# A change to a kernel

A Trainium2 kernel in raw Bass for eight cores. Each change is traced through the code before it is run; then its result is given, and at the end why.

## The inputs

From the reference program:

~~~python
kernel_name = 'mk_seq_preln_d1_jaxref_4096_ecf172'
def setup_inputs(seed: int = 0):
    np.random.seed(seed)
    _w = jnp.asarray
    def _L0_attn_setup():
        import jax, jax.numpy as jnp
        import numpy as np
        B, S, D_IN = (2, 2048, 4096)
        D_OUT, N_HEADS, N_KV = (4096, 32, 8)
        HEAD_DIM = D_OUT // N_HEADS
        GROUP = N_HEADS // N_KV
        CTX = 4096
        ROPE_BASE = 10000.0
        def precompute_rope(head_dim, theta_base, context_length):
            inv_freq = 1.0 / theta_base ** (jnp.arange(0, head_dim, 2, dtype=jnp.float32) / head_dim)
            pos = jnp.arange(context_length, dtype=jnp.float32)
            angles = pos[:, None] * inv_freq[None, :]
            angles = jnp.concatenate([angles, angles], axis=1)
            return (jnp.cos(angles), jnp.sin(angles))
        def compute_rope(x, cos, sin):
            s, hd = (x.shape[2], x.shape[3])
            x1, x2 = (x[..., :hd // 2], x[..., hd // 2:])
            rotated = jnp.concatenate([-x2, x1], axis=-1)
            c = cos[:s][None, None]
            si = sin[:s][None, None]
            return x * c + rotated * si
        key = jax.random.key(seed)
        kx, kq, kk, kv, ko = jax.random.split(key, 5)
        scale = 0.02
        x = jax.random.normal(kx, (B, S, D_IN), dtype=jnp.float32)
        Wq = jax.random.normal(kq, (D_IN, D_OUT), dtype=jnp.float32) * scale
        Wk = jax.random.normal(kk, (D_IN, N_KV * HEAD_DIM), dtype=jnp.float32) * scale
        Wv = jax.random.normal(kv, (D_IN, N_KV * HEAD_DIM), dtype=jnp.float32) * scale
        Wo = jax.random.normal(ko, (D_OUT, D_OUT), dtype=jnp.float32) * scale
        cos, sin = precompute_rope(HEAD_DIM, ROPE_BASE, CTX)
        return {'x': x, 'Wq': Wq, 'Wk': Wk, 'Wv': Wv, 'Wo': Wo, 'cos': cos, 'sin': sin}
    _L0_attn_in = _L0_attn_setup()
    def _L0_ffn_setup():
        import jax, jax.numpy as jnp
        import numpy as np
        key = jax.random.key(seed)
        k = jax.random.split(key, 6)
        x = jax.random.normal(k[0], (4, 2048, 4096), jnp.float32)
        W = jax.random.normal(k[1], (4096, 4096), jnp.float32) * 0.02
        bias = jax.random.normal(k[2], (4096,), jnp.float32) * 0.02
        A = jax.random.normal(k[3], (16, 16, 4096), jnp.float32) * 0.02
        Bf = jax.random.normal(k[4], (16, 4096, 16), jnp.float32) * 0.02
        coeffs = jax.random.uniform(k[5], (16,), jnp.float32)
        scales = jnp.full((16,), 0.5, jnp.float32)
        return {'x': x, 'W': W, 'bias': bias, 'A': A, 'Bf': Bf, 'coeffs': coeffs, 'scales': scales}
    _L0_ffn_in = _L0_ffn_setup()
    _d = {
        "L0_attn_x": _L0_attn_in["x"],
        "L0_attn_Wq": _L0_attn_in["Wq"],
        "L0_attn_Wk": _L0_attn_in["Wk"],
        "L0_attn_Wv": _L0_attn_in["Wv"],
        "L0_attn_Wo": _L0_attn_in["Wo"],
        "L0_attn_cos": _L0_attn_in["cos"],
        "L0_attn_sin": _L0_attn_in["sin"],
        "L0_ffn_W": _L0_ffn_in["W"],
        "L0_ffn_bias": _L0_ffn_in["bias"],
        "L0_ffn_A": _L0_ffn_in["A"],
        "L0_ffn_Bf": _L0_ffn_in["Bf"],
        "L0_ffn_coeffs": _L0_ffn_in["coeffs"],
        "L0_ffn_scales": _L0_ffn_in["scales"],
    }
    _x0 = _d["L0_attn_x"]
    _d["L0_attn_x"] = jax.random.normal(jax.random.fold_in(jax.random.key(seed), 1), (8, 2048, 4096), dtype=_x0.dtype)
    del _x0
    return _d
~~~

## The kernel

This version passes the check below. Parts that the changes do not touch are left out, as marked.

~~~python
import math
from contextlib import ExitStack
import numpy as np
import ml_dtypes
import concourse.bass as bass
import concourse.mybir as mybir
from concourse.bass_utils import run_bass_kernel_spmd
F32 = mybir.dt.float32
BF16 = mybir.dt.bfloat16
AF = mybir.ActivationFunctionType
ALU = mybir.AluOpType
AX = mybir.AxisListType
# ... lines 13 to 22 left out
TINY = 1.0e-18
WO, LORA, FFN, NT = 48, 80, 82, 114
NU = 2 * NT
SEM_NAMES = (
# ... lines 27 to 33 stand in the diff
)
def unit_order(H):
    if H == 0:
        head = [(0, 0), (1, 0), (2, 0), (0, 1), (1, 1), (2, 1)]
# ... lines 38 to 41 left out
ROPE = {u: i for i, u in enumerate(u for u in USEQ if u[1] < WO and u[1] % 6 != 1)}
ROPE_UNITS = list(ROPE)
VNUM = {u: i for i, u in enumerate(u for u in USEQ if u[1] < WO and u[1] % 6 == 1)}
# ... lines 45 to 47 left out
class Step:
    def __init__(self, H, h, j, pieces, diag, first, final):
        self.H, self.h, self.j = H, h, j
        self.pieces, self.diag, self.first, self.final = pieces, diag, first, final
        self.unit = 64 * H + 2 * h + j
# ... lines 53 to 69 stand in the diff
        if t != WO:
            out += [(t, b, kc) for kc in range(NKC)]
        elif b == 0:
            out += [(t, 0, kc) for kc in range(28)] + [(t, 1, kc) for kc in range(28)]
            out += [(t, 0, kc) for kc in range(28, 32)] + [(t, 1, kc) for kc in range(28, 32)]
    return out
def score_places(H):
    base = 0 if H == 0 else STEP_END[63]
    at = {}
    for h in range(NH):
        g, i = divmod(h, 4)
        if g < 7:
            p0, span = (6 * g + 4) * 64 + 96 * i, 96
        elif i < 2:
            p0, span = (46 + i) * 64, 64
        else:
            p0, span = 48 * 64 + 22 * (i - 2), 22
        n0 = STEP_END[64 * H + 2 * h - 1] if 64 * H + h > 0 else 0
        cnt = STEP_END[64 * H + 2 * h + 1] - n0
        for k in range(cnt):
            at.setdefault(p0 + (2 * k + 1) * span // (2 * cnt), []).append(n0 + k)
    return at
class Plan:
    def __init__(self):
# ... lines 94 to 99 stand in the diff
        self.hk_at = {}
        self.wait_hk = {}
        self.ln_first()
        for H in (0, 1):
            self.half(H)
        for lst in (self.vec, self.act, self.pool, self.sync):
            lst.sort(key=lambda e: e[:2])
    def put(self, lst, t, *what):
        self.n += 1
        lst.append((t, self.n, what))
    def later(self, t, *what):
        self.n += 1
        self.pend.append((t, self.n, what))
        self.pend.sort()
    def ln_tile(self, i, t0):
        for p in range(4):
            self.put(self.vec, t0 + 1.3 * p, "lnst", i, p)
        self.put(self.act, t0 + 5.3, "lnr", i)
        if i >= 8:
            self.put(self.vec, t0 + 6.6, "lnm", i)
        for p in range(4):
            if i < 8:
                self.put(self.vec, t0 + 5.9 + 0.1 * p, "lnx", i, p)
            else:
                self.put(self.act, t0 + 7.0 + 1.2 * p, "lnx", i, p)
        self.later(t0 + 8.5 if i < 8 else t0 + 14.0, "lntr", i, 0)
        self.later(t0 + 10.2 if i < 8 else t0 + 15.2, "lntr", i, 1)
    def ln_first(self):
        for i in range(8):
            if i >= 4:
                self.put(self.sync, 9.0 * (i - 3) + 9.0, "xld", i)
            self.ln_tile(i, 9.0 * (i + 1))
        self.put(self.vec, 50.0, "sneg", 0)
        self.later(100.0, "wexp")
    def emit(self, H, pos, what):
        kind = what[0]
        self.after[H].setdefault(pos, []).append(what)
        t = self.t
        if kind == "score":
            n = what[1]
            st = STEPS[n]
            self.slots.append(what)
            self.t = t = t + 0.216 * sum(512 - q for _, _, q in st.pieces) / 512
# ... lines 143 to 167 stand in the diff
                self.put(self.vec, t + 0.35, "mkr", H, g)
                self.put(self.act, t + 1.5, "hk", H, g)
                self.hk_at[H, g] = t + 1.5
                for unit, g2 in self.wait_hk.pop((H, g), []):
                    self.put(self.act, t + 1.6, "eb", unit, g2)
                    self.put(self.vec, t + 2.5, "nb", unit)
            elif m >= 2:
                unit = 64 * H + 2 * (4 * g + m - 2) + b
                if (H, g) in self.hk_at:
                    t = max(t, self.hk_at[H, g])
                    self.put(self.act, t + 1.6, "eb", unit, g)
                    self.put(self.vec, t + 2.5, "nb", unit)
# ... lines 180 to 186 stand in the diff
            self.slots.append(what)
            self.t = t = t + 1.2
            self.put(self.act, t + 0.2, "lcopy", what[1], what[2])
            if what[1:] == (15, 1):
                self.put(self.sync, t + 1.0, "cs", 1)
                self.put(self.vec, t + 9.0, "sneg", 1)
        elif kind == "stat":
            self.slots.append(what)
            self.t = t = t + 1.8
            self.put(self.act, t + 0.2, "smn", what[1])
            self.put(self.vec, t + 1.1, "sv", what[1])
            self.put(self.act, t + 2.6, "srr", what[1])
        elif kind == "ssum":
            self.slots.append(what)
# ... lines 201 to 207 stand in the diff
        t = self.t
        if H == 0 and LORA <= tile + 1 < NT:
            self.put(self.vec, t + 2.6, "fold", tile + 1, b)
            if b == 1:
                self.later(t + 8.0, "ssum", tile + 1)
    def unit_end(self, H, tile, b):
        t, pl = self.t, self.put
        u = (H, tile, b)
        if u in ROPE:
            k = ROPE[u]
            pl(self.vec, t + 0.1, "rope1", k)
            pl(self.vec, t + 2.2, "rope2", k)
            pl(self.act, t + 3.2, "sq", k)
            self.later(t + 5.0, "norm", k)
            if H == 0 and tile % 6 == 0 and b == 1:
                pl(self.sync, t + 4.0, "kspill", tile // 6)
        elif u in VNUM:
            pl(self.vec, t + 0.1, "vev", VNUM[u])
            self.later(t + 1.6, "vtr", VNUM[u])
            if H == 0 and b == 1:
                pl(self.sync, t + 4.0, "vspill", tile // 6)
        elif tile < LORA:
            i = 64 * H + 2 * (tile - WO) + b
            pl(self.vec, t + 0.1, "xp", i)
            pl(self.vec, t + 0.9, "ax", i)
            pl(self.act, t + 0.9, "xb", i)
            pl(self.act, t + 1.5, "wsq", i)
            pl(self.vec, t + 2.3, "aq", i)
            pl(self.sync, t + 0.9, "xst", i)
            if 2 * (tile - WO) + b < 60:
                pl(self.sync, t + 1.0, "xl", i + 4)
            if tile == LORA - 1:
                self.later(t + 3.6, "stat", 2 * H + b)
# ... lines 241 to 247 left out
        elif tile < FFN:
            pl(self.vec, t + 0.1, "xa", H, tile - LORA, b)
        else:
            i = 64 * H + 2 * (tile - FFN) + b
            pl(self.vec, t + 0.1, "ffn", i)
# ... lines 253 to 261 left out
    def ln_second(self, t):
        self.put(self.sync, t + 2.5, "xld", 8)
        for i in range(8, 16):
            t0 = t + 24.0 + 56.0 * (i - 8)
            self.ln_tile(i, t0)
            if i < 15:
                self.put(self.sync, t0 + 12.5, "xld", i + 1)
            else:
                self.put(self.sync, t0 + 12.5, "kl", 0)
                self.put(self.sync, t0 + 12.6, "kl", 1)
    def ready(self, H, pos):
        while self.pend and self.pend[0][0] <= self.t:
            self.emit(H, pos, self.pend.pop(0)[2])
    def until(self, H, pos, what):
        done = None
        while done != what:
            t, _, done = self.pend.pop(0)
            self.t = max(self.t, t)
            self.emit(H, pos, done)
    def half(self, H):
        places = score_places(H)
        av = []
        for pos, (tile, b, kc) in enumerate(dense_order(H)):
            if H == 0 and kc == 0 and (tile, b) == (0, 0):
                self.until(H, -1, ("lntr", 3, 1))
            if H == 0 and kc == 0 and (tile, b) == (0, 1):
                self.until(H, pos - 1, ("lntr", 7, 1))
            if kc == 0:
                self.unit_begin(H, tile, b)
            self.t += 0.216
            if kc == NKC - 1:
                if tile >= FFN:
                    self.t += 0.432
                self.unit_end(H, tile, b)
            for n in places.get(pos, ()):
                self.emit(H, pos, ("score", n))
                av.append(n)
                if len(av) > 2:
                    self.emit(H, pos, ("av", av.pop(0)))
            if places and pos > max(places) and av and (pos - max(places)) % 2 == 0:
# ... lines 302 to 313 stand in the diff
        self.x_b = ap(nc.dram_tensor("x_b", [32, 4, 128, 512], F32, kind="ExternalInput"))
        self.wt = ap(nc.dram_tensor("wt", [NT, 128, D], F32, kind="ExternalInput"))
        self.bft = ap(nc.dram_tensor("bft", [32, 128, 256], F32, kind="ExternalInput"))
        self.cosT = ap(nc.dram_tensor("cosT", [HD, S], F32, kind="ExternalInput"))
# ... lines 318 to 328 left out
        st = ExitStack()
        E = st.enter_context
        sb = lambda name, shape, dt: E(nc.sbuf_tensor(name, shape, dt))
        self.RA = sb("RA", [128, 32768], BF16)
        self.RB = sb("RB", [128, 32768], BF16)
        self.KV = sb("KV", [128, 2, 4096], BF16)
        self.WS = sb("WS", [128, 3, NKC, 128], BF16)
# ... lines 336 to 346 stand in the diff
        self.TRI = sb("TRI", [128, 2, 128], BF16)
        self.STAB = sb("STAB", [128, 34], F32)
        self.BIAS = sb("BIAS", [128, 32], F32)
        self.ONE1 = sb("ONE1", [128, 1], F32)
        self.EPSC = sb("EPSC", [128, 1], F32)
        self.WEXP = sb("WEXP", [128, 2], F32)
# ... lines 353 to 375 left out
        st.close()
    def ln_arena(self, H):
        return self.RA if H == 0 else self.RB
    def ctx_arena(self, H):
        return self.RB if H == 0 else self.RA
    def col(self, region, kc, b):
        return region[:, kc * 1024 + b * 512:kc * 1024 + (b + 1) * 512]
    def pbank(self, u):
        return self.PS[:, (u % 2) * 512:(u % 2 + 1) * 512]
    def slot(self, what):
        i = SLOT_OF[what] % 2
        return self.PS[:, 1024 * (i + 1):1024 * (i + 2)]
    def obank(self):
        return self.PS[:, 3072:3584]
    def dbank(self):
        return self.PS[:, 3584:4096]
# ... lines 392 to 394 left out
        q = (self.X1 if H == 0 else self.X0)[:, :].bitcast(BF16)
        return q[:, (h % 4) * 1024:(h % 4 + 1) * 1024]
    def kfm(self, g):
        return self.KV[:, g % 2, 0:2048]
# ... lines 399 to 405 stand in the diff
        return self.KV[:, :, :].rearrange("p a b -> p (a b)").bitcast(F32)
    def xnorm(self, i):
        if i < 8:
            return self.KV[:, 1, :]
# ... lines 410 to 412 left out
    def wsq(self):
        return self.SQ[:, :, :].rearrange("p a b -> p (a b)").bitcast(F32)
    def acc(self, H, which, b):
        return self.trig(H)[:, which * 1024 + b * 512:which * 1024 + (b + 1) * 512]
    def xa(self, ec, b):
        return self.ER[:, ec * 1024 + b * 512:ec * 1024 + (b + 1) * 512]
    def bfw(self, d, ec):
        o = 2048 + (d % 2) * 256 + ec * 128
        return self.ER[:, o:o + 128]
    def stmp(self):
        return self.ER[:, 2560:2816].bitcast(F32)
    def sync_program(self, sp):
# ... lines 425 to 428 left out
        em = self.RC[0:16, 0, 0:256]
        sp.dma_start(em, self.emat).then_inc(s["csm"], 16)
        sp.dma_start(self.CS16[:, 0:1], self.coef).then_inc(s["csm"], 16)
        sp.dma_start(self.CS16[:, 1:2], self.scal).then_inc(s["csm"], 16)
        sp.dma_start(self.BIAS[:, :], self.bias2d).then_inc(s["csm"], 16)
        for _, _, (kind, *a) in PLAN.sync:
# ... lines 435 to 454 left out
    def sync_x(self, sp, i):
# ... lines 456 to 459 left out
        else:
            if i == 8:
                sp.wait_ge(s["pf"], USEQ[0, LORA - 1, 1] + 1)
                sp.wait_ge(s["ks0"], 32 * 4)
                sp.wait_ge(s["ks1"], 32 * 4)
# ... lines 465 to 479 left out
    def sync_v_out(self, sp, g):
        s = self.s
        sp.wait_ge(s["vc"], 2 * g + 2)
        sp.dma_start(self.v_sp[g], self.KV[:, g % 2, 2048:3072]).then_inc(s["ks%d" % (g % 2)], 16)
    def sync_kv_in(self, sp, g):
# ... lines 485 to 487 left out
        if g >= 2:
            sp.wait_ge(s["av"], STEP_END[64 + 8 * (g - 2) + 7])
        sp.dma_start(self.kfm(g)[:, 0:1024], self.k_sp[g]).then_inc(s["kl%d" % (g % 2)], 16)
        sp.dma_start(self.KV[:, g % 2, 2048:3072], self.v_sp[g]).then_inc(s["kl%d" % (g % 2)], 16)
    def sync_residual(self, sp, i):
        s = self.s
        H, r = divmod(i, 64)
        if r < 4:
            sp.wait_ge(s["av"], STEP_END[64 * H + 55])
            if H == 0:
                sp.wait_ge(s["ks0"], 32 * 4)
        else:
            sp.wait_ge(s["pf"], USEQ[H, WO + (r - 4) // 2, r % 2] + 1)
        sp.dma_start(self.xin(i), self.x_b[r // 2, 2 * H + r % 2]).then_inc(s["xl%d" % (i % 4)], 16)
    def sync_xprime_out(self, sp, i):
        s = self.s
        H, r = divmod(i, 64)
        sp.wait_ge(s["pf"], USEQ[H, WO + r // 2, r % 2] + 1)
        sp.dma_start(self.xprime[r // 2, 2 * H + r % 2], self.TT[:, i % 2, :]).then_inc(s["xs%d" % (i % 2)], 16)
    def sync_xprime_in(self, sp, i):
        s = self.s
        H, r = divmod(i, 64)
        if r < 2:
            sp.wait_ge(s["xs%d" % r], 16 * 32 * (H + 1))
            sp.wait_ge(s["cx"], 64 * (H + 1))
        else:
            sp.wait_ge(s["ot"], i - 1)
        sp.dma_start(self.RC[:, i % 2, :], self.xprime[r // 2, 2 * H + r % 2]).then_inc(s["xf%d" % (i % 2)], 16)
    def sync_out(self, sp, i):
        s = self.s
        H, r = divmod(i, 64)
        sp.wait_ge(s["ot"], i + 1)
        sp.dma_start(self.out_b[r // 2, 2 * H + r % 2], self.TT[:, i % 2, :]).then_inc(s["out%d" % (i % 2)], 16)
    def gpsimd_program(self, po):
# ... lines 522 to 529 left out
        for _, _, (kind, *a) in PLAN.pool:
# ... lines 531 to 536 left out
    def pool_weights(self, po, w):
        s = self.s
        if w >= 3:
            H, t = divmod(w - 3, NT)
            po.wait_ge(s["ud"], USEQ[H, t, 1] + 1)
            if H == 0 and t >= LORA:
                po.wait_ge(s["fold"], 2 * (t - LORA) + 2)
        dst = self.WS[:, w % 3, :, :].rearrange("p k c -> p (k c)")
        po.dma_start(dst, self.wt[w % NT]).then_inc(s["w%d" % (w % 3)], 16)
    def pool_lora(self, po, i):
        s = self.s
        H, d = divmod(i, 32)
        if d >= 2:
            po.wait_ge(s["ud"], USEQ[H, FFN + d - 2, 1] + 1)
        else:
            po.wait_ge(s["cx"], 64 * (H + 1))
        o = 2048 + (d % 2) * 256
        po.dma_start(self.ER[:, o:o + 256], self.bft[d]).then_inc(s["bf%d" % (d % 2)], 16)
    def pool_mask(self, po, n):
        s = self.s
        if DIAG[n] == 0:
            po.wait_ge(s["ctri"], 16)
        gap = STEPS[n].diag
        e = self.estep(n)[:, 0:2 * gap].rearrange("p (r c) -> p r c", r=2)[:, :, 0:128]
        po.wait_ge(s["ex"], n + 1)
        po.tensor_tensor(e, e, self.TRI[:, :, :], ALU.mult).then_inc(s["mk"], 1)
    def tensor_program(self, pe):
        s = self.s
        pe.wait_ge(s["cid"], 16)
        for H in (0, 1):
            self.tensor_between(pe, H, -1)
            for pos, (t, b, kc) in enumerate(dense_order(H)):
                self.tensor_dense(pe, H, t, b, kc)
                self.tensor_between(pe, H, pos)
    def tensor_between(self, pe, H, pos):
        for kind, *a in PLAN.after[H].get(pos, ()):
            if kind == "score":
# ... lines 574 to 579 stand in the diff
                self.tensor_v(pe, *a)
            elif kind == "lntr":
                self.tensor_ln(pe, *a)
            elif kind == "stat":
                self.tensor_stat(pe, *a)
            elif kind == "ssum":
# ... lines 586 to 588 left out
    def tensor_dense(self, pe, H, t, b, kc):
        s = self.s
        u, w = USEQ[H, t, b], NT * H + t
        if kc == 0:
# ... lines 593 to 595 left out
            if t == 0:
                pe.wait_ge(s["lc"], 8 * (b + 1) if H == 0 else 32)
            if t == FFN:
                pe.wait_ge(s["xa"], 4 * H + 3 + b)
        if t == WO:
            pe.wait_ge(s["cx"], 64 * H + 2 * kc + b + 1)
        if t == LORA:
            pe.wait_ge(s["xb"], 64 * H + 2 * kc + b + 1)
        src = self.ctx_arena(H) if WO <= t < LORA else self.ln_arena(H)
        out = self.pbank(u)
        mm = pe.matmul(out, self.WS[:, w % 3, kc, :], self.col(src, kc, b),
                       start=(kc == 0), stop=(kc == NKC - 1 and t < FFN))
        if kc == NKC - 1:
            if t >= FFN:
                d = t - FFN
                pe.wait_ge(s["bf%d" % (d % 2)], 16 * (16 * H + d // 2 + 1))
                pe.matmul(out, self.bfw(d, 0), self.xa(0, b), start=False, stop=False)
                mm = pe.matmul(out, self.bfw(d, 1), self.xa(1, b), start=False, stop=True)
            mm.then_inc(s["ud"], 1)
    def slot_free(self, pe, what):
        s = self.s
        n = SLOT_OF[what] - 2
        if n < 0:
            return
# ... lines 620 to 636 stand in the diff
        H, h, j, g = st.H, st.h, st.j, st.h // 4
        if st.first:
            pe.wait_ge(s["qk"], max(ROPE[H, q_tile(h), j], ROPE[H, 6 * g, j]) + 1)
            if H == 1 and h % 4 == 0 and j == 0:
                pe.wait_ge(s["kl%d" % (g % 2)], 32 * (g // 2 + 1))
        self.slot_free(pe, ("score", n))
        ps, q, k = self.slot(("score", n)), self.qhead(H, h), self.kfm(g)
        for kt, c, q0 in st.pieces:
            mm = pe.matmul(ps[:, c:c + 512 - q0], k[:, kt * 128:(kt + 1) * 128],
                           q[:, j * 512 + q0:(j + 1) * 512], start=True, stop=True)
        mm.then_inc(s["sc"], 1)
    def tensor_av(self, pe, n):
        s, st = self.s, STEPS[n]
        H, h, j, g = st.H, st.h, st.j, st.h // 4
        if st.first:
# ... lines 652 to 658 stand in the diff
            pe.wait_ge(s["ex"], n + 1)
        e = self.estep(n)
# ... lines 661 to 682 stand in the diff
        mm.then_inc(s["vt"], 1)
    def tensor_ln(self, pe, i, part):
        s = self.s
        pe.wait_ge(s["xn"], 4 * i + 2 * part + 2)
        self.slot_free(pe, ("lntr", i, part))
        ps, xn = self.slot(("lntr", i, part)).bitcast(BF16), self.xnorm(i)
        for k in range(16):
            c = (16 * part + k) * 128
            mm = pe.transpose(ps[:, k * 128:(k + 1) * 128], xn[:, c:c + 128], self.IDB[:, :])
        mm.then_inc(s["lt"], 1)
    def tensor_stat(self, pe, i):
        s = self.s
        H, b = divmod(i, 2)
        pe.wait_ge(s["aq"], 64 * H + 63 + b)
        self.slot_free(pe, ("stat", i))
        ps = self.slot(("stat", i))
        pe.matmul(ps[:, 0:512], self.ONESD[:, :], self.acc(H, 0, b), start=True, stop=True)
        pe.matmul(ps[:, 512:1024], self.ONESD[:, :], self.acc(H, 1, b),
                  start=True, stop=True).then_inc(s["st"], 1)
    def tensor_wsum(self, pe, t):
        s = self.s
        pe.wait_ge(s["fold"], 2 * (t - LORA) + 2)
        self.slot_free(pe, ("ssum", t))
        pe.matmul(self.slot(("ssum", t))[:, 0:1], self.stmp(), self.ONE1[:, :],
                  start=True, stop=True).then_inc(s["ss"], 1)
# ... lines 708 to 715 stand in the diff
        s = self.s
        ve.memset(self.ONES2[:, :], 1.0).then_inc(s["cm"], 1)
        ve.memset(self.ONESD[:, :], 1.0 / D).then_inc(s["cm"], 1)
        ve.memset(self.ONE1[:, :], 1.0).then_inc(s["cm"], 1)
        ve.memset(self.EPSC[:, :], EPS).then_inc(s["cm"], 1)
        for _, _, (kind, *a) in PLAN.vec:
# ... lines 722 to 734 left out
                self.vector_v(ve, *a)
            elif kind == "nmax":
                self.vector_norm_max(ve, *a)
            elif kind == "mkr":
# ... lines 739 to 746 stand in the diff
                self.vector_xprime(ve, *a)
            elif kind == "ax":
                self.vector_sum_x(ve, *a)
            elif kind == "aq":
                self.vector_sum_sq(ve, *a)
            elif kind == "sv":
# ... lines 753 to 755 left out
            elif kind == "xa":
# ... lines 757 to 797 left out
    def vector_rope_products(self, ve, k):
        s = self.s
        H, t, b = ROPE_UNITS[k]
        u = USEQ[H, t, b]
        ps = self.pbank(u)
# ... lines 803 to 805 left out
        t1, t2 = self.TT[:, 0, :], self.TT[:, 1, :]
# ... lines 807 to 814 left out
        ve.tensor_mul(t1, ps, cos)
        ve.tensor_mul(t2[0:64, :], ps[64:128, :], sin[0:64, :])
        ve.tensor_mul(t2[64:128, :], ps[0:64, :], sin[64:128, :]).then_inc(s["pf"], 1)
    def vector_rope_sum(self, ve, k):
        s = self.s
        H, t, b = ROPE_UNITS[k]
        g, m = divmod(t, 6)
        if m == 0:
            dst = self.kfm(g)[:, H * 1024 + b * 512:H * 1024 + (b + 1) * 512]
            if b == 0 and g >= 2:
                ve.wait_ge(s["av"], STEP_END[64 * H + 8 * (g - 2) + 7])
# ... lines 826 to 829 left out
        else:
            h = 4 * g + m - 2
            dst = self.qhead(H, h)[:, b * 512:(b + 1) * 512]
            if b == 0 and h >= 4:
                ve.wait_ge(s["sc"], STEP_END[64 * H + 2 * (h - 4) + 1])
        ve.wait_ge(s["pf"], USEQ[H, t, b] + 1)
        ve.tensor_add(dst, self.TT[:, 0, :], self.TT[:, 1, :]).then_inc(s["qk"], 1)
    def vector_v(self, ve, v):
# ... lines 838 to 840 left out
        if v >= 1:
            ve.wait_ge(s["vt"], v)
        ve.tensor_copy(self.VS[:, :], self.pbank(u)).then_inc(s["pf"], 1)
    def vector_norm_max(self, ve, k):
# ... lines 845 to 851 stand in the diff
            ve.tensor_reduce(dst, ps, AX.X, ALU.max).then_inc(s["mx"], 1)
        else:
            unit = 64 * H + 2 * (4 * g + m - 2) + b
            dst = self.MQ[:, unit % 16:unit % 16 + 1]
# ... lines 856 to 858 left out
            ve.tensor_reduce(dst, ps, AX.X, ALU.max).then_inc(s["mx"], 1)
            ve.wait_ge(s["mx"], k + 1)
            ve.tensor_scalar_max(dst, dst, TINY).then_inc(s["mq"], 1)
# ... lines 862 to 868 left out
        ve.tensor_scalar_max(self.MK1[:, :], self.MK1[:, :], TINY).then_inc(s["mkr"], 1)
    def vector_bound(self, ve, unit):
        s, c = self.s, slice(unit % 16, unit % 16 + 1)
        ve.wait_ge(s["eb"], unit + 1)
# ... lines 873 to 892 stand in the diff
        H, r = divmod(i, 64)
        u = USEQ[H, WO + r // 2, r % 2]
        ve.wait_ge(s["ud"], u + 1)
        ve.wait_ge(s["xl%d" % (i % 4)], 16 * (i // 4 + 1))
# ... lines 897 to 902 left out
        ve.tensor_add(self.TT[:, i % 2, :], self.pbank(u), self.xin(i)).then_inc(s["pf"], 1)
    def vector_sum_x(self, ve, i):
        s = self.s
        H, r = divmod(i, 64)
        a = self.acc(H, 0, r % 2)
        ve.wait_ge(s["pf"], USEQ[H, WO + r // 2, r % 2] + 1)
        if r < 2:
            ve.tensor_copy(a, self.TT[:, i % 2, :]).then_inc(s["ax"], 1)
        else:
            ve.wait_ge(s["ax"], i - 1)
            ve.tensor_add(a, a, self.TT[:, i % 2, :]).then_inc(s["ax"], 1)
    def vector_sum_sq(self, ve, i):
        s = self.s
        H, r = divmod(i, 64)
        a = self.acc(H, 1, r % 2)
# ... lines 918 to 923 left out
    def vector_var(self, ve, i):
        s = self.s
        H, b = divmod(i, 2)
        mn = self.acc(H, 0, b)
        ve.wait_ge(s["cx"], 64 * (H + 1))
# ... lines 929 to 938 stand in the diff
        if t > LORA:
            ve.wait_ge(s["ss"], t - LORA)
        ve.tensor_reduce(self.stmp()[:, c], self.WS[:, t % 3, :, c].rearrange("p k c -> p c k"),
                         AX.X, ALU.add).then_inc(s["fold"], 1)
    def vector_xa(self, ve, H, ec, b):
        s = self.s
        u = USEQ[H, LORA + ec, b]
        ve.wait_ge(s["ud"], u + 1)
        ve.wait_ge(s["smn"], 2 * H + b + 1)
        ve.wait_ge(s["sv"], 2 * H + 2)
        if ec + b > 0:
# ... lines 950 to 959 stand in the diff
        d, b = divmod(r, 2)
        u = USEQ[H, FFN + d, b]
        ve.wait_ge(s["ud"], u + 1)
        if H == 0:
            ve.wait_ge(s["sb"], d + 3)
        if r == 0:
            ve.wait_ge(s["xa"], 4 * H + 4)
# ... lines 967 to 983 stand in the diff
        ac.wait_ge(s["cm"], 4)
        for _, _, (kind, *a) in PLAN.act:
            if kind == "lnr":
# ... lines 987 to 995 left out
            elif kind == "eb":
                self.scalar_bound(ac, *a)
            elif kind == "vcopy":
# ... lines 999 to 1004 stand in the diff
                self.scalar_xprime(ac, *a)
            elif kind == "wsq":
                self.scalar_xsquare(ac, *a)
            elif kind == "smn":
                self.scalar_mean(ac, *a)
            elif kind == "srr":
                self.scalar_rstd(ac, *a)
            elif kind == "scopy":
# ... lines 1013 to 1019 stand in the diff
        if i >= 1:
            ac.wait_ge(s["rs"], i)
        if i >= 2:
# ... lines 1023 to 1033 left out
    def scalar_ln_copy(self, ac, i, part):
        s = self.s
        H, r = divmod(i, 8)
        dst = self.ln_arena(H)[:, :].rearrange("p (k t) -> p k t", k=32)
        dst = dst[:, 16 * part:16 * (part + 1), r * 128:(r + 1) * 128]
        src = self.slot(("lntr", i, part)).bitcast(BF16).rearrange("p (k t) -> p k t", k=16)
        ac.wait_ge(s["lt"], 2 * i + part + 1)
        ac.copy(dst, src).then_inc(s["lc"], 1)
    def scalar_square(self, ac, k):
        s = self.s
        H, t, b = ROPE_UNITS[k]
# ... lines 1045 to 1052 left out
        ac.activation(self.SQ[:, k % 2, :], src, AF.Square).then_inc(s["sqd"], 1)
# ... lines 1054 to 1073 left out
    def scalar_v(self, ac, v):
        s = self.s
        H, t, b = V_UNITS[v]
        g = t // 6
        kt = 8 * H + 4 * b
        dst = self.KV[:, g % 2, 2048 + kt * 128:2048 + (kt + 4) * 128]
        if b == 0 and g >= 2:
            ac.wait_ge(s["av"], STEP_END[64 * H + 8 * (g - 2) + 7])
            if H == 0:
                ac.wait_ge(s["ks%d" % (g % 2)], 32 * (g // 2))
# ... lines 1084 to 1104 stand in the diff
            ac.wait_ge(s["wx"], 1)
        if unit == 64:
            ac.wait_ge(s["ot"], 64)
        ac.activation(rc, self.dbank(), AF.Ln).then_inc(s["ln"], 1)
        ac.wait_ge(s["ln"], unit + 1)
        ac.activation(rc, rc, AF.Exp, scale=-1.0).then_inc(s["rb"], 1)
    def scalar_xprime(self, ac, i):
        s = self.s
        H, r = divmod(i, 64)
        ac.wait_ge(s["pf"], USEQ[H, WO + r // 2, r % 2] + 1)
        ac.copy(self.col(self.ln_arena(H), r // 2, r % 2), self.TT[:, i % 2, :]).then_inc(s["xb"], 1)
    def scalar_xsquare(self, ac, i):
# ... lines 1117 to 1119 left out
        ac.activation(self.wsq(), self.TT[:, i % 2, :], AF.Square).then_inc(s["sw"], 1)
    def scalar_mean(self, ac, i):
        s = self.s
        H, b = divmod(i, 2)
        ac.wait_ge(s["st"], i + 1)
        ac.mul(self.acc(H, 0, b), self.slot(("stat", i))[:, 0:512], -1.0).then_inc(s["smn"], 1)
    def scalar_rstd(self, ac, i):
        s = self.s
        H, b = divmod(i, 2)
        v = self.acc(H, 1, b)
        ac.wait_ge(s["sv"], i + 1)
        ac.activation(v, v, AF.Ln, bias=self.EPSC[:, :]).then_inc(s["lr"], 1)
        ac.wait_ge(s["lr"], i + 1)
        ac.activation(v, v, AF.Exp, scale=-0.5).then_inc(s["rr"], 1)
    def scalar_wsum(self, ac, t):
        s = self.s
        ac.wait_ge(s["ss"], t - LORA + 1)
        ac.copy(self.STAB[:, t - LORA:t - LORA + 1], self.slot(("ssum", t))[:, 0:1]).then_inc(s["sb"], 1)
# ... lines 1138 to 1149 left out
def kernel(L0_attn_x, L0_attn_Wq, L0_attn_Wk, L0_attn_Wv, L0_attn_Wo,
# ... lines 1151 to 1171 left out
    common = dict(wt=wt, bft=bft, cosT=cosT, sinT=sinT, bias2d=bias2d, coef=coef, scal=scal,
                  emat=emat, identc=identc, tric=tric)
    in_maps = []
    for c in range(8):
        m = dict(common)
        m["x_tm"] = np.ascontiguousarray(x[c])
        m["x_b"] = np.ascontiguousarray(x[c].T.reshape(32, 128, 4, 512).transpose(0, 2, 1, 3))
        in_maps.append(m)
# ... lines 1180 to 1184 left out
~~~

## The check

Each version is built for the chip and then run in the instruction-level simulator with its race detector on. The run must end, and the outputs must be finite and agree with the reference within bounds. A version can fail by a data race, a semaphore race, a deadlock, NaN or inf, wrong values, a read of memory that it has not written, or a refusal by the build. The simulator fills memory that was never written with NaN and refuses most reads of bytes that still belong to an earlier tile.

## Change 1, to the kernel above

~~~diff
--- before.py
+++ after.py
@@ -27,7 +27,7 @@
     "cid", "ctri", "csm", "cm", "wrow", "wx", "wxe",
     "w0", "w1", "w2", "xt0", "xt1", "xt2", "xt3", "xtb", "nr", "bs", "la", "lb", "lr", "rs", "xn", "lt", "lc",
     "cs", "sn", "ud", "pf", "t2", "qk", "sqd", "nm", "mx", "mq", "mkx", "mkr", "lk", "hk", "eb", "nb",
-    "vt", "vc", "ks0", "ks1", "kl0", "kl1", "sc", "ex", "mk", "av", "oc", "ln", "rb", "cx",
+    "vt", "vc", "ks0", "ks1", "kl0", "kl1", "sc", "ex", "mk", "av", "da", "dn", "oc", "ln", "rb", "cx",
     "xl0", "xl1", "xl2", "xl3", "xs0", "xs1", "xb", "sw", "ax", "aq",
     "st", "smn", "sm2", "sv", "rr", "fold", "ss", "sb", "xa", "bf0", "bf1", "xf0", "xf1",
     "f2", "ot", "out0", "out1",
@@ -53,17 +53,18 @@
         self.cols = max(c + 512 - q for _, c, q in pieces)
 def steps_of(H, h, j):
     n = 4 * (2 * H + j)
-    out = [Step(H, h, j, [(k, 0, 0), (k + 1, 512, 0)], None, k == 0, False) for k in range(0, n, 2)]
-    out.append(Step(H, h, j, [(n, 0, 0), (n + 1, 512, 128)], 512, n == 0, False))
-    out.append(Step(H, h, j, [(n + 2, 0, 256), (n + 3, 256, 384)], 256, False, True))
-    return out
+    out = [Step(H, h, j, [(n, 0, 0), (n + 1, 512, 128)], 512, True, False),
+           Step(H, h, j, [(n + 2, 0, 256), (n + 3, 256, 384)], 256, False, n == 0)]
+    return out + [Step(H, h, j, [(k, 0, 0), (k + 1, 512, 0)], None, False, k == n - 2) for k in range(0, n, 2)]
 STEPS = [st for H in (0, 1) for h in range(NH) for j in (0, 1) for st in steps_of(H, h, j)]
 STEP_END = {}
 DIAG = {}
+SUMS = [0]
 for _n, _st in enumerate(STEPS):
     STEP_END[_st.unit] = _n + 1
     if _st.diag:
         DIAG[_n] = len(DIAG)
+    SUMS.append(SUMS[-1] + (3 if _st.diag and _st.final else 2))
 def dense_order(H):
     out = []
     for t, b in unit_order(H):
@@ -94,6 +95,7 @@
         self.after = ({}, {})
         self.vec, self.act, self.pool, self.sync = [], [], [], []
         self.slots = []
+        self.dbank = []
         self.pend = []
         self.n = 0
         self.t = 0.0
@@ -143,25 +145,32 @@
             self.put(self.act, t + 0.3, "exp", n)
             if st.diag:
                 self.put(self.pool, t + 1.6, "mask", n)
+            self.put(self.vec, t + (2.6 if st.diag else 1.7), "dsum", n)
+            if st.final:
+                self.later(t + (5.6 if st.diag else 4.4), "den", st.unit)
         elif kind == "av":
             n = what[1]
             st = STEPS[n]
-            self.t = t = t + 0.432 * sum(512 - q for _, _, q in st.pieces) / 512
+            self.t = t = t + 0.216 * sum(512 - q for _, _, q in st.pieces) / 512
             if st.final:
-                self.put(self.vec, t + 0.2, "ocopy", st.unit)
-                self.put(self.act, t + 0.25, "rb", st.unit)
-                self.put(self.vec, t + 2.0, "ctx", st.unit)
+                self.put(self.act, t + 0.2, "ocopy", st.unit)
                 h = st.h
                 if h == 27 and st.j == 1:
                     for i in range(4):
                         self.put(self.sync, t + 1.0, "xl", 64 * H + i)
                 if H == 1 and h % 4 == 3 and h < 24 and st.j == 1:
                     self.put(self.sync, t + 1.0, "kl", h // 4 + 2)
+        elif kind == "den":
+            unit = what[1]
+            self.dbank.append(what)
+            self.t = t = t + 0.216
+            self.put(self.act, t + 0.3, "rb", unit)
+            self.put(self.vec, t + 2.0, "ctx", unit)
         elif kind == "norm":
             k = what[1]
             H, tile, b = ROPE_UNITS[k]
             g, m = divmod(tile, 6)
-            self.slots.append(what)
+            self.dbank.append(what)
             self.t = t = t + 0.216
             self.put(self.vec, t + 0.3, "nmax", k)
             if m == 0 and b == 1:
@@ -180,7 +189,7 @@
                 else:
                     self.wait_hk.setdefault((H, g), []).append((unit, g))
         elif kind == "vtr":
-            self.slots.append(what)
+            self.dbank.append(what)
             self.t = t = t + 0.4
             self.put(self.act, t + 0.3, "vcopy", what[1])
         elif kind == "lntr":
@@ -201,7 +210,7 @@
             self.t = t = t + 0.2
             self.put(self.act, t + 0.3, "scopy", what[1])
         elif kind == "wexp":
-            self.slots.append(what)
+            self.dbank.append(what)
             self.t = t = t + 0.2
             self.put(self.act, t + 0.3, "wexpc")
     def unit_begin(self, H, tile, b):
@@ -302,12 +311,13 @@
                 self.emit(H, pos, ("av", av.pop(0)))
             self.ready(H, pos)
 PLAN = Plan()
+DBANK_BEFORE = dict(zip(PLAN.dbank[1:], PLAN.dbank))
 SLOT_OF = {}
 for _n, _w in enumerate(PLAN.slots):
     SLOT_OF[_w] = _n
 class B:
     def __init__(self):
-        nc = bass.Bass("TRN2", target_bir_lowering=False)
+        nc = bass.Bass("TRN2", target_bir_lowering=False, dynamic_dma_scratch_size=8192)
         self.nc = nc
         ap = lambda t: t.ap()
         self.x_tm = ap(nc.dram_tensor("x_tm", [S, D], F32, kind="ExternalInput"))
@@ -336,11 +346,13 @@
         self.X0 = sb("X0", [128, 2048], F32)
         self.X1 = sb("X1", [128, 2048], F32)
         self.TT = sb("TT", [128, 2, 512], F32)
-        self.ER = sb("ER", [128, 3072], BF16)
+        self.ER = sb("ER", [128, 4096], BF16)
         self.SQ = sb("SQ", [128, 2, 512], BF16)
         self.VS = sb("VS", [128, 512], BF16)
         self.RC = sb("RC", [128, 2, 512], F32)
-        self.OC = sb("OC", [128, 512], F32)
+        self.OC = sb("OC", [128, 2, 512], F32)
+        self.ACC = sb("ACC", [128, 512], F32)
+        self.ACCB = sb("ACCB", [128, 2, 512], BF16)
         self.ONES2 = sb("ONES2", [128, 128], BF16)
         self.IDB = sb("IDB", [128, 128], BF16)
         self.ONESD = sb("ONESD", [128, 128], F32)
@@ -399,7 +411,7 @@
     def vtok(self, g, kt):
         return self.KV[:, g % 2, 2048 + kt * 128:2048 + (kt + 1) * 128]
     def estep(self, n):
-        return self.ER[:, (n % 3) * 1024:(n % 3 + 1) * 1024]
+        return self.ER[:, (n % 4) * 1024:(n % 4 + 1) * 1024]
     def xtile(self, i):
         if i < 8:
             return self.RB[:, (i % 4) * 8192:(i % 4 + 1) * 8192].bitcast(F32)
@@ -574,6 +586,8 @@
                 self.tensor_scores(pe, *a)
             elif kind == "av":
                 self.tensor_av(pe, *a)
+            elif kind == "den":
+                self.tensor_den(pe, *a)
             elif kind == "norm":
                 self.tensor_norm(pe, *a)
             elif kind == "vtr":
@@ -620,17 +634,22 @@
         kind, *a = PLAN.slots[n]
         if kind == "score":
             pe.wait_ge(s["ex"], a[0] + 1)
+        elif kind == "lntr":
+            pe.wait_ge(s["lc"], 2 * a[0] + a[1] + 1)
+        elif kind == "stat":
+            pe.wait_ge(s["sv"], a[0] + 1)
+        else:
+            pe.wait_ge(s["sb"], a[0] - LORA + 1)
+    def dbank_free(self, pe, what):
+        s = self.s
+        kind, *a = DBANK_BEFORE.get(what, (None,))
+        if kind == "den":
+            pe.wait_ge(s["ln"], a[0] + 1)
         elif kind == "norm":
             pe.wait_ge(s["mx"], a[0] + 1)
         elif kind == "vtr":
             pe.wait_ge(s["vc"], a[0] + 1)
-        elif kind == "lntr":
-            pe.wait_ge(s["lc"], 2 * a[0] + a[1] + 1)
-        elif kind == "stat":
-            pe.wait_ge(s["sv"], a[0] + 1)
-        elif kind == "ssum":
-            pe.wait_ge(s["sb"], a[0] - LORA + 1)
-        else:
+        elif kind == "wexp":
             pe.wait_ge(s["wxe"], 1)
     def tensor_scores(self, pe, n):
         s, st = self.s, STEPS[n]
@@ -652,7 +671,6 @@
             pe.wait_ge(s["vc"], VNUM[H, 6 * g + 1, j] + 1)
             if st.unit >= 1:
                 pe.wait_ge(s["oc"], st.unit)
-                pe.wait_ge(s["ln"], st.unit)
         if st.diag:
             pe.wait_ge(s["mk"], DIAG[n] + 1)
         else:
@@ -661,22 +679,27 @@
         for i, (kt, c, q0) in enumerate(st.pieces):
             first, final = st.first and i == 0, st.final and i == 1
             part = e[:, c:c + 512 - q0]
-            pe.matmul(self.dbank()[:, q0:512], self.ONES2[:, :], part, start=first, stop=final)
             mm = pe.matmul(self.obank()[:, q0:512], self.vtok(g, kt), part, start=first, stop=final)
         mm.then_inc(s["av"], 1)
+    def tensor_den(self, pe, unit):
+        s = self.s
+        pe.wait_ge(s["da"], SUMS[STEP_END[unit]])
+        self.dbank_free(pe, ("den", unit))
+        pe.matmul(self.dbank(), self.ONES2[:, :], self.ACCB[:, unit % 2, :],
+                  start=True, stop=True).then_inc(s["dn"], 1)
     def tensor_norm(self, pe, k):
         s = self.s
         if k == 0:
             pe.wait_ge(s["cm"], 4)
         pe.wait_ge(s["sqd"], k + 1)
-        self.slot_free(pe, ("norm", k))
-        pe.matmul(self.slot(("norm", k))[:, 0:512], self.ONES2[:, :], self.SQ[:, k % 2, :],
+        self.dbank_free(pe, ("norm", k))
+        pe.matmul(self.dbank(), self.ONES2[:, :], self.SQ[:, k % 2, :],
                   start=True, stop=True).then_inc(s["nm"], 1)
     def tensor_v(self, pe, v):
         s = self.s
         pe.wait_ge(s["pf"], USEQ[V_UNITS[v]] + 1)
-        self.slot_free(pe, ("vtr", v))
-        ps = self.slot(("vtr", v)).bitcast(BF16)
+        self.dbank_free(pe, ("vtr", v))
+        ps = self.dbank().bitcast(BF16)
         for i in range(4):
             mm = pe.transpose(ps[:, i * 128:(i + 1) * 128], self.VS[:, i * 128:(i + 1) * 128],
                               self.IDB[:, :])
@@ -708,8 +731,8 @@
     def tensor_wexp(self, pe):
         s = self.s
         pe.wait_ge(s["wrow"], 1)
-        self.slot_free(pe, ("wexp",))
-        ps, em = self.slot(("wexp",)), self.RC[0:16, 0, 0:256]
+        self.dbank_free(pe, ("wexp",))
+        ps, em = self.dbank(), self.RC[0:16, 0, 0:256]
         pe.matmul(ps[:, 0:1], em[:, 0:128], self.WROW[:, :], start=True, stop=True)
         pe.matmul(ps[:, 1:2], em[:, 128:256], self.WROW[:, :], start=True, stop=True).then_inc(s["wx"], 1)
     def vector_program(self, ve):
@@ -739,8 +762,8 @@
                 self.vector_key_max(ve, *a)
             elif kind == "nb":
                 self.vector_bound(ve, *a)
-            elif kind == "ocopy":
-                self.vector_o(ve, *a)
+            elif kind == "dsum":
+                self.vector_sum_e(ve, *a)
             elif kind == "ctx":
                 self.vector_ctx(ve, *a)
             elif kind == "xp":
@@ -845,7 +868,7 @@
         s = self.s
         H, t, b = ROPE_UNITS[k]
         g, m = divmod(t, 6)
-        ps = self.slot(("norm", k))[:, 0:512]
+        ps = self.dbank()
         if m == 0:
             dst = self.MKC[:, g, 2 * H + b:2 * H + b + 1]
             ve.wait_ge(s["nm"], k + 1)
@@ -873,20 +896,39 @@
         if unit >= 16:
             ve.wait_ge(s["ex"], STEP_END[unit - 16])
         ve.tensor_scalar(self.NEGB[:, c], self.EB[:, c], -RSQ, LIFT, ALU.mult, ALU.add).then_inc(s["nb"], 1)
-    def vector_o(self, ve, unit):
-        s = self.s
-        if unit >= 1:
-            ve.wait_ge(s["cx"], unit)
-        if unit == 64:
-            ve.wait_ge(s["ot"], 64)
-        ve.wait_ge(s["av"], STEP_END[unit])
-        ve.tensor_copy(self.OC[:, :], self.obank()).then_inc(s["oc"], 1)
+    def vector_sum_e(self, ve, n):
+        s, st, e = self.s, STEPS[n], self.estep(n)
+        acc, c = self.ACC, SUMS[n]
+        if st.diag:
+            ve.wait_ge(s["mk"], DIAG[n] + 1)
+        else:
+            ve.wait_ge(s["ex"], n + 1)
+        if c > 0:
+            ve.wait_ge(s["da"], c)
+        if st.final and st.unit >= 2:
+            ve.wait_ge(s["dn"], st.unit - 1)
+        out = self.ACCB[:, st.unit % 2, :]
+        if st.first:
+            ve.tensor_copy(acc[:, :], e[:, 0:512]).then_inc(s["da"], 1)
+            ve.wait_ge(s["da"], c + 1)
+            ve.tensor_add(acc[:, 128:512], acc[:, 128:512], e[:, 512:896]).then_inc(s["da"], 1)
+        elif st.diag:
+            ve.tensor_add(acc[:, 256:512], acc[:, 256:512], e[:, 0:256]).then_inc(s["da"], 1)
+            ve.wait_ge(s["da"], c + 1)
+            ve.tensor_add(acc[:, 384:512], acc[:, 384:512], e[:, 256:384]).then_inc(s["da"], 1)
+            if st.final:
+                ve.wait_ge(s["da"], c + 2)
+                ve.tensor_copy(out, acc[:, :]).then_inc(s["da"], 1)
+        else:
+            ve.tensor_add(acc[:, :], acc[:, :], e[:, 0:512]).then_inc(s["da"], 1)
+            ve.wait_ge(s["da"], c + 1)
+            ve.tensor_add(out if st.final else acc[:, :], acc[:, :], e[:, 512:1024]).then_inc(s["da"], 1)
     def vector_ctx(self, ve, unit):
         s = self.s
         H, r = divmod(unit, 64)
         ve.wait_ge(s["oc"], unit + 1)
         ve.wait_ge(s["rb"], unit + 1)
-        ve.tensor_mul(self.col(self.ctx_arena(H), r // 2, r % 2), self.OC[:, :],
+        ve.tensor_mul(self.col(self.ctx_arena(H), r // 2, r % 2), self.OC[:, unit % 2, :],
                       self.RC[:, unit % 2, :]).then_inc(s["cx"], 1)
     def vector_xprime(self, ve, i):
         s = self.s
@@ -929,10 +971,10 @@
         if b == 1:
             ve.wait_ge(s["sv"], i)
         ve.wait_ge(s["smn"], i + 1)
-        ve.tensor_mul(self.OC[:, :], mn, mn).then_inc(s["sm2"], 1)
+        ve.tensor_mul(self.OC[:, 0, :], mn, mn).then_inc(s["sm2"], 1)
         ve.wait_ge(s["sm2"], i + 1)
         ve.tensor_sub(self.acc(H, 1, b), self.slot(("stat", i))[:, 512:1024],
-                      self.OC[:, :]).then_inc(s["sv"], 1)
+                      self.OC[:, 0, :]).then_inc(s["sv"], 1)
     def vector_fold(self, ve, t, part):
         s, c = self.s, slice(64 * part, 64 * (part + 1))
         ve.wait_ge(s["w%d" % (t % 3)], 16 * (t // 3 + 1))
@@ -950,10 +992,10 @@
             ve.wait_ge(s["xa"], 4 * H + 2 * ec + b)
         ve.wait_ge(s["sb"], ec + 1)
         ve.wait_ge(s["wxe"], 1)
-        ve.scalar_tensor_tensor(self.OC[:, :], self.acc(H, 0, b), self.STAB[:, ec:ec + 1], self.pbank(u),
+        ve.scalar_tensor_tensor(self.OC[:, 0, :], self.acc(H, 0, b), self.STAB[:, ec:ec + 1], self.pbank(u),
                                 ALU.mult, ALU.add).then_inc(s["pf"], 1)
         ve.wait_ge(s["pf"], u + 1)
-        ve.tensor_scalar_mul(self.xa(ec, b), self.OC[:, :], self.WEXP[:, ec:ec + 1]).then_inc(s["xa"], 1)
+        ve.tensor_scalar_mul(self.xa(ec, b), self.OC[:, 0, :], self.WEXP[:, ec:ec + 1]).then_inc(s["xa"], 1)
     def vector_ffn(self, ve, i):
         s = self.s
         H, r = divmod(i, 64)
@@ -967,17 +1009,17 @@
             ve.wait_ge(s["ax"], 64 * H + 64)
         else:
             ve.wait_ge(s["ot"], i)
-        ve.scalar_tensor_tensor(self.OC[:, :], self.acc(H, 0, b), self.STAB[:, d + 2:d + 3], self.pbank(u),
+        ve.scalar_tensor_tensor(self.OC[:, 0, :], self.acc(H, 0, b), self.STAB[:, d + 2:d + 3], self.pbank(u),
                                 ALU.mult, ALU.add).then_inc(s["pf"], 1)
         ve.wait_ge(s["pf"], u + 1)
         if d == 0:
             ve.wait_ge(s["rr"], 2 * H + b + 1)
-        ve.tensor_mul(self.OC[:, :], self.OC[:, :], self.acc(H, 1, b)).then_inc(s["f2"], 1)
+        ve.tensor_mul(self.OC[:, 0, :], self.OC[:, 0, :], self.acc(H, 1, b)).then_inc(s["f2"], 1)
         ve.wait_ge(s["f2"], i + 1)
         ve.wait_ge(s["xf%d" % (i % 2)], 16 * (i // 2 + 1))
         if i >= 2:
             ve.wait_ge(s["out%d" % (i % 2)], 16 * (i // 2))
-        ve.scalar_tensor_tensor(self.TT[:, i % 2, :], self.OC[:, :], self.BIAS[:, d:d + 1],
+        ve.scalar_tensor_tensor(self.TT[:, i % 2, :], self.OC[:, 0, :], self.BIAS[:, d:d + 1],
                                 self.RC[:, i % 2, :], ALU.add, ALU.add).then_inc(s["ot"], 1)
     def scalar_program(self, ac):
         s = self.s
@@ -999,6 +1041,8 @@
                 self.scalar_v(ac, *a)
             elif kind == "exp":
                 self.scalar_exp(ac, *a)
+            elif kind == "ocopy":
+                self.scalar_o(ac, *a)
             elif kind == "rb":
                 self.scalar_recip(ac, *a)
             elif kind == "xb":
@@ -1013,7 +1057,7 @@
                 self.scalar_wsum(ac, *a)
             else:
                 ac.wait_ge(s["wx"], 1)
-                ac.copy(self.WEXP[:, :], self.slot(("wexp",))[:, 0:2]).then_inc(s["wxe"], 1)
+                ac.copy(self.WEXP[:, :], self.dbank()[:, 0:2]).then_inc(s["wxe"], 1)
     def scalar_ln_scale(self, ac, i):
         s = self.s
         ac.wait_ge(s["bs"], 5 * i + 5)
@@ -1084,21 +1128,30 @@
         if H == 1 and g == 0 and b == 0:
             ac.wait_ge(s["xn"], 64)
         ac.wait_ge(s["vt"], v + 1)
-        ac.copy(dst, self.slot(("vtr", v)).bitcast(BF16)[:, 0:512]).then_inc(s["vc"], 1)
+        ac.copy(dst, self.dbank().bitcast(BF16)[:, 0:512]).then_inc(s["vc"], 1)
     def scalar_exp(self, ac, n):
         s, st = self.s, STEPS[n]
         c = st.unit % 16
         if st.first:
             ac.wait_ge(s["nb"], st.unit + 1)
-        if n >= 3:
-            ac.wait_ge(s["av"], n - 2)
+        if n >= 4:
+            ac.wait_ge(s["av"], n - 3)
+            ac.wait_ge(s["da"], SUMS[n - 3])
         ac.wait_ge(s["sc"], n + 1)
         ac.activation(self.estep(n)[:, 0:st.cols], self.slot(("score", n))[:, 0:st.cols], AF.Exp,
                       bias=self.NEGB[:, c:c + 1], scale=RSQ).then_inc(s["ex"], 1)
+    def scalar_o(self, ac, unit):
+        s = self.s
+        if unit >= 2:
+            ac.wait_ge(s["cx"], unit - 1)
+        if unit == 64:
+            ac.wait_ge(s["ot"], 64)
+        ac.wait_ge(s["av"], STEP_END[unit])
+        ac.copy(self.OC[:, unit % 2, :], self.obank()).then_inc(s["oc"], 1)
     def scalar_recip(self, ac, unit):
         s = self.s
         rc = self.RC[:, unit % 2, :]
-        ac.wait_ge(s["av"], STEP_END[unit])
+        ac.wait_ge(s["dn"], unit + 1)
         if unit >= 2:
             ac.wait_ge(s["cx"], unit - 1)
         if unit == 0:
~~~

### Trace

1. Hunks in order.
- Semaphores "da", "dn" added.
- `steps_of`: diagonal steps first, full steps last; `SUMS` counts "da" increments.
- `Plan`: list `dbank`; "dsum" on vec, "den" on PE; "ocopy" moves to act; "rb" and "ctx" now hang on "den"; norm, vtr, wexp move to `dbank`.
- `DBANK_BEFORE`; DMA scratch 8192.
- ER 3072 to 4096 columns, OC doubled, ACC and ACCB new; `estep` modulo 4.
- PE: `tensor_den`, `dbank_free`; ln wait and ones-matmul removed from `tensor_av`.
- Vector: `vector_o` becomes `vector_sum_e`; OC uses get an index.
- Scalar: `scalar_o`, new waits in `scalar_exp` and `scalar_recip`.

2. Space. Growth per partition is ER 2048 + OC 2048 + ACC 2048 + ACCB 2048 = 8192 bytes. The scratch, stated as 16 KiB by the Trainium skill's SBUF page, is asked for as 8192, which gives 8192 back. The balance is zero if the builder honours the argument.

3. Step order and sums. Unit 0 has n=0: steps (0,1 diag) and (2,3 diag, final): SUMS 0, 2, 5. Unit 1 has n=4: diag, diag, full, full: 7, 9, 11, 13. The code increments 2, then 3 when diag and final, else 2. They agree. The first PV matmul has q0=0, so it starts all 512 columns; later pieces add to all or some of these columns. `tensor_copy(acc, e[:,0:512])` covers all of ACC before any add. Closed.

4. E slots. `scalar_exp` n>=4 waits av n-3 and da SUMS[n-3], so step n-4 has been read by both PE and Vector; the in-place mask was awaited by both. ACCB: the final write waits dn unit-1, so den unit-2 has read that half. ACC is one buffer, chained by da on one engine. Closed.

5. Bank 7. Users: den, norm, vtr, wexp. `dbank_free` waits ln, mx, vc or wxe of the previous user, taken from the emission order, which is PE order. Readers are single and awaited. In `slot_free` the remaining kinds are score, lntr, stat, ssum. Bank 6: `scalar_o` reads, next unit's av waits oc. Closed.

6. OC. `scalar_o` writes OC[unit%2] after cx unit-1, so ctx of unit-2 is done; unit 64 waits ot 64. `vector_var` waits cx 64(H+1). Closed.

7. End of attention: is den of unit 63 issued before the dense matmul at kc=31, b=1 that waits cx 64? In H=1 the last score lies at local position 43 of tile 48. Then three avs add 1.3 and positions 44 to 58 add 3.24, total 4.5 >= 4.4, so den is issued about position 58, before position 63. Closed.

8. Queue order of the new pair: "ctx" is now timed from den, "ocopy" from the final av. `vector_ctx` waits `s["oc"], unit + 1`, so Vector stands at ctx until Scalar runs ocopy. Can ctx be queued before its ocopy's time, and does Scalar hold something in front of ocopy that needs Vector work behind ctx?

9. Times for H=0, head h=0, p0=256. Six steps, span 96: positions +8, +24, +40, +56, +72, +88; next head +104, +120. Unit ends fall at +31, +63, +95. Unit 1's final step is the one at +88. Set t=0 after that score. Its "den" is due at 4.4 (not diag).
- At +88 the av of two steps earlier (diag, 384 columns) adds 0.162.
- Positions +89..+95: 1.512, so unit end at t=1.674. By the regular order the unit is (5,0), a Q unit: norm due at 6.674. (Part of `unit_order` is left out; the group sequence g*6+m fits.)
- +96..+104: 1.944 gives 3.618; score of next head 0.378 gives 3.996; av 0.432 gives 4.428. den is due: t=4.644. rb at 4.944, ctx at 6.644.
- Ten positions later t=6.804, norm is emitted: t=7.02. nmax on vec at 7.32; hk of group 0 is long past, so eb on act at 7.02+1.6=8.62.
- +120: t=8.316; score 0.162 gives 8.478; now `len(av) > 2` pops unit 1's final step: +0.432 = 8.91. ocopy on act at 9.11.

10. The sorted queues are therefore: vec ... ctx(1) at 6.644, nmax at 7.32; act ... eb at 8.62, ocopy(1) at 9.11. If den slipped one position, ctx would be 6.86, still before 7.32.

11. The waits. Vector: ctx(1) waits oc>=2. Only ocopy(1) makes oc 2. Scalar: eb for the (5,0) unit stands ahead of it. `scalar_bound` is left out, but EB is the per-unit bound; its per-unit input MQ is finished by `ve.tensor_scalar_max(dst, dst, TINY).then_inc(s["mq"], 1)` inside nmax, so a correct eb waits for mq. Cycle: ctx(1) -> ocopy(1) -> eb -> nmax -> ctx(1). ScalarE and VectorE queues are strict FIFO by the Trainium skill's PSUM page, so nothing overtakes.

12. Is it a single accident? Heads i=0..3 have the same phase. For i=1 the third unit is a K unit with b=1: mkr at 7.37 on vec, hk at 8.52 on act, again before ocopy at 9.11 and after ctx. hk consumes the key maximum, so the same cycle forms. Before the change ocopy was on Vector at av+0.2 and ctx at av+2.0, in the same queue, so this inversion could not arise.

13. H=1 for comparison: steps lie about 7 positions apart, so two steps pass in about 5 and ocopy precedes ctx. The inversion belongs to H=0, which runs first.

14. Weighing. Buffers, banks, counts and space close. The plan times den's ctx from the score while ocopy follows an av that lags by two scores; in H=0 that lag is about 8.9 against 6.6, and a norm's Scalar work lies in the gap. The cycle depends on fixed queue order, not on run-time speed. The one unseen link is eb's wait on mq. Forecast: the run stops in a deadlock at unit 1 of the first half.

Verdict before the run: it deadlocks (chance of passing: 10 in 100).

### Result

The version deadlocked.

~~~text
DeadlockException: Deadlock detected!
simulate(): machine quiescent with 5 timeline(s) still parked — deadlock:
  Core 0: ACT waits for DVE, DVE waits for ACT.
  Core 0: ACT is stuck at I-34183 (EventSemaphore, just before kernel.py:1114): s_mq (Sem133) is 6 and must be >= 7. DVE I-24797 (TensorScalarPtr, kernel.py:884) would add 1, but comes 6 instructions after I-24791, where DVE is stuck; 121 more instructions would add to it.
  Core 0: DVE is stuck at I-24791 (EventSemaphore, just before kernel.py:931): s_oc (Sem152) is 1 and must be >= 2. ACT I-34194 (TensorCopy, kernel.py:1150) would add 1, but comes 11 instructions after I-34183, where ACT is stuck; 126 more instructions would add to it.
  Core 0: PE is stuck at I-3118 (EventSemaphore, just before kernel.py:682): s_oc (Sem152) is 1 and must be >= 2. ACT I-34194 (TensorCopy, kernel.py:1150) would add 1, but comes 11 instructions after I-34183, where ACT is stuck; 126 more instructions would add to it.
  Core 0: SP is stuck at I-68 (EventSemaphore, just before kernel.py:491): s_qk (Sem129) is 9 and must be >= 12. DVE I-24814 (TensorTensor, kernel.py:859) would add 1, but comes 23 instructions after I-24791, where DVE is stuck; 150 more instructions would add to it.
  Core 0: PL is stuck at I-1204 (EventSemaphore, just before kernel.py:574): s_ex (Sem147) is 7 and must be >= 8. ACT I-34192 (Activation, kernel.py:1141) would add 1, but comes 9 instructions after I-34183, where ACT is stuck; 632 more instructions would add to it.
~~~

## Trying a fix

Steps 9 to 11 of the trace found this fault: DVE parks at unit 1's ctx with s_oc 1 below 2, while ACT parks at eb with s_mq 6 below 7 and its ocopy 11 instructions later. A repair must queue ctx after ocopy; timing "den" from the final av orders both, and keeps the last ctx early enough.

~~~diff
--- before.py
+++ after.py
@@ -147,6 +147,4 @@
                 self.put(self.pool, t + 1.6, "mask", n)
             self.put(self.vec, t + (2.6 if st.diag else 1.7), "dsum", n)
-            if st.final:
-                self.later(t + (5.6 if st.diag else 4.4), "den", st.unit)
         elif kind == "av":
             n = what[1]
@@ -155,4 +153,5 @@
             if st.final:
                 self.put(self.act, t + 0.2, "ocopy", st.unit)
+                self.later(t + 0.4, "den", st.unit)
                 h = st.h
                 if h == 27 and st.j == 1:
~~~

ocopy is planned 0.2 after the final av, and ctx at least 2.6 after it, so no norm work can separate them in the wrong order. The final dsum stays ahead of den even where the last heads crowd. For unit 63 in H=1 the av falls at position 47; ctx lands near 2.65 after it, before xp at about 3.77, which needs that ctx through position 63. The old due time would have put ctx behind that xp. Left-out waits and numerical bounds remain the risk. Chance of passing: 79 in 100.

The patched version passed the check.

The run confirms that planning den 0.4 after the unit's last PV step cures the fault: ctx on the DVE list is planned later than ocopy on the ACT list in both halves. That order is enough for this cycle, but it is more than a repair of it must have: the need here is only that nothing ahead of ocopy on ACT waits for DVE work behind ctx. The unit that the text before the run calls unit 63 in H=1 is unit 127; its positions and times are those of unit 127. The patched version was not run on a chip. The change's moves stay. Given up is the overlap of den and rb with the PV steps that lag behind the scores. The forecast's point about the last ctx and xp was not tested alone.

## Why change 1 failed

The rule comes from the code and the skill page. ScalarE and VectorE each run their list sorted by planned time, and the Trainium skill's PSUM page makes the ScalarE and VectorE queues strict FIFO. A wait is safe only if what feeds it stands behind nothing that needs work queued after the wait.

In the kernel before the change, ocopy and ctx sat on one DVE list at `t + 0.2` and `t + 2.0`, both timed from the final PV step.

A chip would hang too, since these waits cannot be satisfied in queue order.

The trace in hindsight. The forecast was right. Steps 9 to 11 decided it.

Step 7 is false at "before position 63. Closed." PE order holds, but with den at position 58 `"ctx"` of H=1's last unit, 127, is queued 2.0 later, and xp of tile 48, b=1 comes 1.08 + 0.1 = 1.18 later. So xp would block DVE on `ud` while PE waits for that ctx: likely a second deadlock, not run by itself. The step also mixes the halves: position 43 is H=1's, where the last unit is 127 and the wait is for cx 128. Unit 63 and cx 64 belong to H=0, whose last score lies at position 42; there too xp would be queued before that ctx. The patched version removes this as well: with den due 0.4 after the final PV step at position 47, ctx comes about 2.65 after that step and xp about 3.77.

Step 11 guessed the wait on mq; the message confirms it. Step 12 rests on the left-out unit order and was not reached.

To carry over. When a change moves one of two dependent operations to another engine and takes their queue places from different events, compare the planned times of both, and of the work between them, on every engine's list; checking only PE's order is not enough.
